# A change to a kernel

A Trainium2 kernel in raw Bass. Each change is traced through the code before it is run; then its result is given, and at the end why.

## The inputs

The reference program's inputs, by name, type and shape:

~~~text
L0_attn_x: float32 [1, 8192, 512]
L0_attn_W_in: float32 [2048, 512]
L0_attn_W_conv: float32 [1024, 1, 4]
L0_attn_W_xproj: float32 [64, 1024]
L0_attn_W_dt: float32 [1024, 32]
L0_attn_b_dt: float32 [1024]
L0_attn_A_log: float32 [1024, 16]
L0_attn_D: float32 [1024]
L0_attn_W_out: float32 [512, 1024]
L0_ffn_w_gate: float32 [1408, 512]
L0_ffn_w_up: float32 [1408, 512]
L0_ffn_w_down: float32 [512, 1408]
L0_c: float32 [1, 512]
L0_wmod: float32 [512, 3072]
~~~

## The kernel

This version passes the check below. Parts that the changes do not touch are left out, as marked.

~~~python
from contextlib import ExitStack
import concourse.bass as bass
from concourse import mybir
P = 128
F32 = mybir.dt.float32
F32R = mybir.dt.float32r
I32 = mybir.dt.int32
BF16 = mybir.dt.bfloat16
ALU = mybir.AluOpType
ACT = mybir.ActivationFunctionType
AX = mybir.AxisListType
LN_EPS = 1e-5
TILES = 2
T = TILES * P
GROUP = 4
SLOTS = 8
# ... lines 17 to 60 stand in the diff
    def shift(self, d):
        return Chunk(self.reg, self.off + d)
    def at(self, per, add=0):
        assert self.reg is None or per * self.off + add > 0
        return self.place(per, add)
    def place(self, per, add=0):
        static = per * self.off + add
        return static if self.reg is None else self.reg * (2 * per) + static
def wait(eng, sem, value):
# ... lines 70 to 88 stand in the diff
    NB = w_out.shape[1]
    DI = NB * P
    N = a_log.shape[2]
    KT = DM // P
    R = w_dt.shape[0]
    TAPS = w_conv.shape[2]
    NG = N // GROUP
    POS = NB * NG
    PAIRS = NB // 2
    CH = L // T
    assert CH % 2 == 0 and POS == 32 and 2 * N == 32 and R == 32
    ITEMS = work_items()
    BANK = {(k, a): b for k, a, _, b in ITEMS}
    SHIFT = {(k, a): s for k, a, s, _ in ITEMS}
    def uses(kind, arg, c):
        body = c.shift(-SHIFT[kind, arg])
        bank = BANK[kind, arg]
        peers = [(k, a, s) for k, a, s, b in ITEMS if b == bank]
        per, add = 0, 0
# ... lines 108 to 114 stand in the diff
            if (k, a) == (kind, arg):
                break
            if lo is None or 0 <= lo + s < CH:
                add += 1
        return add if lo is not None else body.at(per, add)
    stored = nc.dram_tensor("x_after_mamba", (L, DM), F32, kind="Internal").ap() if phases > 1 else out
    mod_rows = nc.dram_tensor("ffn_modulation", (3, DM), F32, kind="Internal").ap()
    keep = ExitStack()
    with keep:
        def exists_tile(t):
            return t.reg is not None or 0 <= t.off < L // P
# ... lines 126 to 132 left out
        with mamba:
# ... lines 134 to 146 left out
            with setup:
# ... lines 148 to 170 left out
                with nc.Block() as block:
                    @block.sync
                    def _(sp):
# ... lines 174 to 179 left out
                    def _(pool):
# ... lines 181 to 185 left out
                    def _(act):
# ... lines 187 to 193 left out
                    def _(pe):
# ... lines 195 to 209 left out
                    def _(dve):
# ... lines 211 to 230 left out
                        for ps, mag, sign in ((rows_ps[0], ga_mag, ga_sign), (rows_ps[3], gb_mag, gb_sign)):
                            dve.tensor_scalar(mag[:, :], mag[:, :], 0.25, None, ALU.max).then_inc(own, 1)
                            dve.tensor_scalar(sign[:, :], ps[:, :], 0.0, 2.0, ALU.is_ge, ALU.mult).then_inc(own, 1)
                        dve.wait_ge(own, 4)
                        dve.scalar_tensor_tensor(ga_mag[:, :], ga_sign[:, :], -1.0, ga_mag[:, :], ALU.add, ALU.mult).then_inc(own, 1)
                        dve.scalar_tensor_tensor(ffn_rows[:, 2, :], gb_sign[:, :], -1.0, gb_mag[:, :], ALU.add, ALU.mult).then_inc(rows_out, 1)
# ... lines 237 to 239 left out
            b_all = sb("b_all", [P, N, T])
            c_all = sb("c_all", [P, N, T])
# ... lines 242 to 245 left out
            xt = sb("xt", [P, TILES, DM])
            xr = sb("xr", [P, TILES, DM])
            sp_e = sb("sp_e", [P, 2, T])
            sp_s = sb("sp_s", [P, 2, T])
            delta = sb("delta", [P, 2, 2, T])
            du = sb("du", [P, 2, 2, T])
            ring = sb("ring", [P, SLOTS, GROUP, T])
# ... lines 253 to 263 left out
            x1_one = sb("x1_one", [P, 2])
            ps = lambda name, shape: mamba.enter_context(nc.psum_tensor(name, shape, F32))
            work_ps = [ps(f"work_ps{i}", [P, 2, T]) for i in range(4)]
            decay_ps = [ps(f"decay_ps{i}", [P, 2, T]) for i in range(2)]
            y_ps = [ps(f"y_ps{i}", [P, 2 * TILES, P])[:, 0:TILES, :] for i in range(2)]
            bank_ready = [sem(f"bank_ready{i}") for i in range(4)]
# ... lines 270 to 276 stand in the diff
                return decay_ps[(u // 2) % 2][:, u % 2, :]
            def delta_written(q, c):
                return bank_free[D_BANK], plus(uses("d", q, c), 1)
# ... lines 280 to 296 stand in the diff
            def token_rows(dram, c):
                return dram[bass.ds(c.place(T), T), :].rearrange("(s p) d -> p s d", p=P)
            with nc.Block() as block:
# ... lines 300 to 312 stand in the diff
                            sp.dma_start(token_rows(stored, last), xr[:, :, :]).then_inc(S["x1_saved"], 16)
                            if exists(c):
                                wait(sp, S["x1_saved"], last.at(16, 16))
                                sp.dma_start(xr[:, :, :], token_rows(x, c)).then_inc(S["xr_loaded"], 16)
                    each_body(Runner(sp, body))
                    sp.wait_ge(S["x1_saved"], 16 * CH)
                @block.gpsimd
                def _(pool):
                    def u_of(q, c):
                        wait(pool, S["xc_ready"], c.at(1, 1))
                        wait(pool, *delta_written(q, c))
# ... lines 324 to 345 stand in the diff
                @block.scalar
                def _(act):
                    def ln_seed(_, c):
                        wait(act, S["ln_ready"], c.at(3, 3))
                        act.activation(ln_a[:, :], ln_mv[:, :, 1], ACT.Ln, bias=eps[:, 0:1]).then_inc(S["seed_ready"], 1)
                        wait(act, S["seed_ready"], c.at(2, 1))
                        act.activation(ln_r0[:, :], ln_a[:, :], ACT.Exp, scale=-0.5).then_inc(S["seed_ready"], 1)
                    def ln_apply(_, c):
                        wait(act, S["ln_chain"], c.at(5, 5))
                        for s in range(TILES):
                            act.activation(xt[:, s, :], xt[:, s, :], ACT.Identity, bias=neg_mr[:, s:s + 1],
                                           scale=rstd[:, s:s + 1]).then_inc(S["xn_ready"], 1)
                    def h_out(half, c):
                        b = BANK["h", half]
                        wait(act, bank_ready[b], plus(uses("h", half, c), 1))
                        for i in range(2):
# ... lines 362 to 364 left out
                            op.then_inc(S["h_ready"], 1)
                        act.wait_ge(S["h_ready"], c.at(4, 2 * half + 2))
                        act.sem_inc(bank_free[b], 1)
                    def in_out(q, c):
                        b = BANK["i", q]
                        if q == 0:
                            wait(act, S["raw_ready"], c.at(PAIRS))
                            act.activation(raw[:, :, 0:TAPS - 1], raw[:, :, T:T + TAPS - 1], ACT.Copy).then_inc(S["halo_done"], 1)
                            wait(act, S["halo_done"], c.at(1, 1))
                        wait(act, bank_ready[b], plus(uses("i", q, c), 1))
                        act.activation(raw[:, 2 * q:2 * q + 2, TAPS - 1:], work_ps[b][:, :, :], ACT.Copy).then_inc(S["raw_ready"], 1)
                        wait(act, S["raw_ready"], c.at(PAIRS, q + 1))
                        act.sem_inc(bank_free[b], 1)
                    def pre_out(kind, dst):
                        def run(q, c):
                            b = BANK[kind, q]
                            wait(act, bank_ready[b], plus(uses(kind, q, c), 1))
                            act.activation(dst[c.parity][:, 2 * q:2 * q + 2, :], work_ps[b][:, :, :], ACT.Copy).then_inc(bank_free[b], 1)
                        return run
                    def silu(_, c):
                        for kind in "cz":
                            for q in range(PAIRS):
                                wait(act, bank_free[BANK[kind, q]], plus(uses(kind, q, c), 1))
# ... lines 388 to 390 left out
                    def x_out(_, c):
                        wait(act, bank_ready[D_BANK], plus(uses("x", 0, c), 1))
                        act.activation(dt_low[0:R, :], work_ps[D_BANK][2 * N:2 * N + R, 0, :], ACT.Copy).then_inc(S["dt_ready"], 1)
                        act.activation(bc_parts[0:2 * N, :], work_ps[D_BANK][0:2 * N, 0, :], ACT.Copy).then_inc(S["hi_ready"], 1)
                    def softplus(q, c):
                        n = 4 * q
                        v = work_ps[D_BANK]
                        wait(act, bank_ready[D_BANK], plus(uses("d", q, c), 1))
                        act.activation(sp_e[:, :, :], v[:, :, :], ACT.Abs).then_inc(S["sp_chain"], 1)
                        wait(act, S["sp_chain"], c.at(3 * PAIRS, 3 * q + 1))
                        act.activation(sp_e[:, :, :], sp_e[:, :, :], ACT.Exp, scale=-1.0).then_inc(S["sp_chain"], 1)
                        wait(act, S["sp_chain"], c.at(3 * PAIRS, 3 * q + 2))
                        act.activation(sp_s[:, :, :], sp_e[:, :, :], ACT.Identity, bias=one[:, 0:1]).then_inc(S["sp_chain"], 1)
                        wait(act, S["sp_chain"], c.at(3 * PAIRS, 3 * q + 3))
                        wait(act, S["u_ready"], c.at(PAIRS, q - 1))
                        act.activation(delta[:, q % 2, :, :], sp_s[:, :, :], ACT.Ln).then_inc(S["lnp_ready"], 1)
                    def y_out(j, c):
                        wait(act, S["sum_done"], c.at(POS, NG * (j + 1)))
                        wait(act, S["y_ready"], c.at(NB, j - 1))
                        act.activation(y_t[:, j % 2, :, :], y_ps[j % 2][:, :, :], ACT.Copy).then_inc(S["yt_ready"], 1)
                    def bcast_out(w, c):
                        b = BANK["b", w]
                        wait(act, bank_ready[b], plus(uses("b", w, c), 1))
                        n = 2 * w % N
                        if w < N // 2:
                            wait(act, S["ub_ready"], c.at(POS, -NG + n // GROUP + 1))
# ... lines 417 to 423 stand in the diff
                    HAVE = {"ln_seed": ln_seed, "ln_apply": ln_apply, "h_out": h_out, "in_out": in_out,
                            "conv_out": pre_out("c", xc), "z_out": pre_out("z", zs), "silu": silu, "x_out": x_out,
                            "softplus": softplus, "y_out": y_out, "bcast_out": bcast_out}
                    def body(c):
                        for pos in range(POS):
                            if exists(c):
                                j, g = divmod(pos, NG)
                                for i in range(GROUP):
                                    n = GROUP * g + i
                                    u = N * j + n
                                    if g == 0 and i == 0 and j % 2 == 0:
                                        wait(act, *delta_written(j // 2, c))
                                    if u % 2 == 0:
                                        wait(act, S["scan_done"], c.at(NB * N, u - DECAYS + 2))
                                    act.activation(unit_slot(u), delta[:, (j // 2) % 2, j % 2, :], ACT.Exp,
                                                   scale=rate[:, j, n:n + 1]).then_inc(S["decay_ready"], 1)
                            for step, arg, cc in steps(c, pos):
                                if step in HAVE:
                                    HAVE[step](arg, cc)
# ... lines 443 to 446 left out
                def _(dve):
                    def ln_stats(_, c):
                        wait(dve, S["x_loaded"], c.at(16, 16))
                        for s in range(TILES):
                            dve.bn_stats(ln_raw[:, s, :], xt[:, s, :]).then_inc(S["ln_ready"], 1)
                        wait(dve, S["ln_ready"], c.at(3, 2))
                        dve.sem_inc(S["held"], 1)
# ... lines 454 to 456 left out
                    def ln_newton(_, c):
                        wait(dve, S["seed_ready"], c.at(2, 2))
                        dve.tensor_tensor(ln_a[:, :], ln_r0[:, :], ln_r0[:, :], ALU.mult).then_inc(S["ln_chain"], 1)
                        wait(dve, S["ln_chain"], c.at(5, 1))
                        dve.scalar_tensor_tensor(ln_a[:, :], ln_mv[:, :, 1], LN_EPS, ln_a[:, :], ALU.add, ALU.mult).then_inc(S["ln_chain"], 1)
                        wait(dve, S["ln_chain"], c.at(5, 2))
                        dve.tensor_scalar(ln_a[:, :], ln_a[:, :], -0.5, 1.5, ALU.mult, ALU.add).then_inc(S["ln_chain"], 1)
                        wait(dve, S["ln_chain"], c.at(5, 3))
                        dve.tensor_tensor(rstd[:, :], ln_r0[:, :], ln_a[:, :], ALU.mult).then_inc(S["ln_chain"], 1)
                        wait(dve, S["ln_chain"], c.at(5, 4))
                        dve.scalar_tensor_tensor(neg_mr[:, :], ln_mv[:, :, 0], -1.0, rstd[:, :], ALU.mult, ALU.mult).then_inc(S["ln_chain"], 1)
                    def x_out(_, c):
                        wait(dve, S["hi_ready"], c.at(1, 1))
                        wait(dve, S["dt_ready"], c.at(1, 1))
                        dve.tensor_tensor(bc_parts[2 * N:4 * N, :], work_ps[D_BANK][0:2 * N, 0, :],
                                          bc_parts[0:2 * N, :].bitcast(F32), ALU.subtract).then_inc(bank_free[D_BANK], 1)
                    def delta_of(q, c):
                        wait(dve, S["lnp_ready"], c.at(PAIRS, q + 1))
                        dve.scalar_tensor_tensor(sp_e[:, :, :], sp_s[:, :, :], -1.0, sp_e[:, :, :], ALU.add,
                                                 ALU.subtract).then_inc(S["dl_chain"], 1)
                        wait(dve, S["dl_chain"], c.at(2 * PAIRS, 2 * q + 1))
                        d = delta[:, q % 2, :, :]
                        dve.tensor_tensor(d, d, sp_e[:, :, :], ALU.subtract).then_inc(S["dl_chain"], 1)
                        wait(dve, S["dl_chain"], c.at(2 * PAIRS, 2 * q + 2))
                        dve.scalar_tensor_tensor(d, work_ps[D_BANK][:, :, :], 0.0, d, ALU.max, ALU.add).then_inc(bank_free[D_BANK], 1)
                    def y_gate(j, c):
                        b = BANK["y", j]
                        y = xc[c.parity][:, j, :]
                        wait(dve, bank_ready[b], plus(uses("y", j, c), 1))
                        dve.scalar_tensor_tensor(y, y, dskip[:, j:j + 1], work_ps[b][:, 0, :], ALU.mult, ALU.add).then_inc(bank_free[b], 1)
                        wait(dve, bank_free[b], plus(uses("y", j, c), 1))
                        wait(dve, S["zs_ready"], c.at(1, 1))
                        dve.tensor_tensor(y, y, zs[c.parity][:, j, :], ALU.mult).then_inc(S["y_ready"], 1)
                    def residual(s, c):
                        wait(dve, bank_ready[D_BANK], plus(uses("o", s, c), 1))
                        wait(dve, S["xr_loaded"], c.at(16, 16))
                        flat = work_ps[D_BANK][:, :, :].rearrange("p a b -> p (a b)")
                        dve.tensor_tensor(xr[:, s, :], xr[:, s, :], flat, ALU.add).then_inc(bank_free[D_BANK], 1)
                        wait(dve, bank_free[D_BANK], plus(uses("o", s, c), 1))
                        dve.bn_stats(x1_raw[:, :], xr[:, s, :]).then_inc(S["x1_done"], 1)
                        wait(dve, S["x1_done"], c.at(2, s + 1))
                        dve.sem_inc(S["held"], 1)
                        dve.bn_aggr(x1_one[:, :], x1_raw[:, :]).then_inc(S["mv_chain"], 1)
                        wait(dve, S["mv_chain"], c.at(4, 2 * s + 1))
                        mv_flat = x1_mv[:, :, :].rearrange("p a b -> p (a b)")
                        dve.tensor_copy(mv_flat[:, bass.ds(c.place(2 * TILES, 2 * s), 2)], x1_one[:, :]).then_inc(S["mv_chain"], 1)
                    HAVE = {"ln_stats": ln_stats, "ln_newton": ln_newton, "x_out": x_out, "delta": delta_of,
                            "y_gate": y_gate, "residual": residual}
                    def scans(pos, c):
                        j, g = divmod(pos, NG)
                        wait(dve, S["ub_ready"], c.at(POS, pos + 1))
                        wait(dve, S["saved"], c.at(POS, pos - POS + 1))
                        for i in range(GROUP):
                            u = N * j + GROUP * g + i
                            line = ring[:, pos % SLOTS, i, :]
                            if u % 2 == 0:
                                wait(dve, S["decay_ready"], c.at(NB * N, u + 2))
                            dve.tensor_tensor_scan(line, unit_slot(u), line, state[:, j, GROUP * g + i:GROUP * g + i + 1],
                                                   ALU.mult, ALU.add).then_inc(S["scan_done"], 1)
                    def save_states(pos, c):
# ... lines 517 to 537 stand in the diff
                                if step in HAVE:
                                    HAVE[step](arg, cc)
                    dve.memset(state[:, :, :], 0.0).then_inc(S["cleared"], 1)
                    dve.memset(raw[:, :, T:T + TAPS - 1], 0.0).then_inc(S["cleared"], 1)
                    dve.memset(dt_low[R:R + 1, :], 1.0).then_inc(S["cleared"], 1)
                    dve.wait_ge(S["cleared"], 3)
                    each_body(Runner(dve, body))
                @block.tensor
                def _(pe):
                    def take(kind, arg, c):
                        b = BANK[kind, arg]
                        wait(pe, bank_free[b], uses(kind, arg, c))
                        return b, work_ps[b]
                    def h_turn(half, c):
# ... lines 552 to 557 left out
                        op.then_inc(bank_ready[b], 1)
                    def in_mm(kind, base):
                        def run(q, c):
                            wait(pe, S["h_ready"], c.at(4, 4))
# ... lines 562 to 567 left out
                            op.then_inc(bank_ready[b], 1)
                        return run
                    def conv_mm(q, c):
                        wait(pe, S["raw_ready"], c.at(PAIRS, q + 1))
# ... lines 572 to 576 left out
                        op.then_inc(bank_ready[b], 1)
                    def x_mm(_, c):
# ... lines 579 to 583 left out
                        op.then_inc(bank_ready[b], 1)
                    def dt_mm(q, c):
# ... lines 586 to 590 left out
                        op.then_inc(bank_ready[b], 1)
                    def bcast_mm(w, c):
                        wait(pe, bank_free[D_BANK], plus(uses("x", 0, c), 1))
                        b, dst = take("b", w, c)
                        for i in range(2):
                            row = 2 * w + i
                            op = pe.matmul(dst[:, i, :], pick[:, row:row + 1].to_broadcast((4 * N, P)), bc_parts[:, :],
                                           start=True, stop=True)
                        op.then_inc(bank_ready[b], 1)
                    def y_turn(j, c):
                        wait(pe, S["yt_ready"], c.at(NB, j + 1))
                        b, dst = take("y", j, c)
                        for s in range(TILES):
                            op = pe.transpose(dst[:, 0, s * P:(s + 1) * P], y_t[:, j % 2, s, :], ident[:, :])
                        op.then_inc(bank_ready[b], 1)
                    def proj_mm(arg, c):
                        s, half = arg
                        if half == 0:
                            wait(pe, S["y_ready"], c.at(NB, NB))
                            take("o", s, c)
                        flat = work_ps[D_BANK][:, :, :].rearrange("p a b -> p (a b)")
                        for j in range(half * NB // 2, (half + 1) * NB // 2):
                            op = pe.matmul(flat, xc[c.parity][:, j, s * P:(s + 1) * P], wout[:, j, :],
                                           start=(j == 0), stop=(j == NB - 1))
                        if half == 1:
                            op.then_inc(bank_ready[D_BANK], 1)
                    HAVE = {"h_turn": h_turn, "in_mm": in_mm("i", 0), "z_mm": in_mm("z", DI), "conv_mm": conv_mm, "x_mm": x_mm,
                            "dt_mm": dt_mm, "bcast_mm": bcast_mm, "y_turn": y_turn, "proj_mm": proj_mm}
                    def sum_states(pos, c):
# ... lines 620 to 626 stand in the diff
                                               is_transpose=True, start=(g == 0 and i == 0 and s == 0),
                                               stop=(g == NG - 1 and i == GROUP - 1 and s == TILES - 1), skip_group_check=True)
# ... lines 629 to 641 stand in the diff
        F = w_gate.shape[0]
        FT = F // P
        QB = 16
        HB, XB = F // QB, DM // QB
        NT = L // P
        CUTS = [(0, 512), (512, 512), (1024, F - 1024)]
        ROWS = [("up_gate", w_gate, r, 0) for r in range(FT)] + [("up_gate", w_up, r, 1) for r in range(FT)]
# ... lines 649 to 653 left out
        with ffn:
# ... lines 655 to 699 left out
            with prep:
# ... lines 701 to 710 left out
                def target(piece, part):
                    r, k, n = piece
                    kind, _, tile, which = ROWS[r]
# ... lines 714 to 717 left out
                def done(r):
                    return len([p for p in pieces if p[0] <= r])
                Q_OPS = 10
                with nc.Block() as block:
                    @block.sync
                    def _(sp):
# ... lines 724 to 731 left out
                    def _(dve):
# ... lines 733 to 738 left out
                        for r, (kind, _, tile, _) in enumerate(ROWS):
                            n = width(r)
                            nb = n // QB
                            src, v, step = wrow[r % 2][:, 0:n], wq[r % 2][:, 0:n], hstep[:, 0:n]
# ... lines 743 to 778 left out
                    def _(pe):
# ... lines 780 to 787 left out
                    def _(act):
# ... lines 789 to 795 left out
            with main:
# ... lines 797 to 820 left out
                with nc.Block() as block:
                    @block.sync
                    def _(sp):
                        def body(t):
                            ahead, before = t.shift(2), t.shift(-1)
                            if exists_tile(ahead):
                                wait(sp, S["xn_ready"], ahead.at(1, -1))
                                sp.dma_start(xa[:, ahead.parity, :], rows(stored, ahead)).then_inc(xa_loaded[ahead.parity], 16)
                            if exists_tile(t):
                                if t.reg is not None or t.off >= 2:
                                    sp.wait_ge(out_saved[t.parity], pair(t, -1))
                                sp.dma_start(xres[:, t.parity, :], rows(stored, t)).then_inc(xres_loaded[t.parity], 16)
                            if exists_tile(before):
                                wait(sp, S["out_ready"], before.at(1, 1))
                                sp.dma_start(rows(out, before), xres[:, before.parity, :]).then_inc(out_saved[before.parity], 16)
# ... lines 836 to 839 left out
                    def _(act):
# ... lines 841 to 850 left out
                        def body(t):
                            ahead, before = t.shift(1), t.shift(-1)
                            if exists_tile(t.shift(2)):
                                norm(t.shift(2))
                            if exists_tile(t):
                                silu_gate(t, 0)
                                silu_gate(t, 1)
                            if exists_tile(before):
                                for i, (k, n) in enumerate(TURNS):
                                    wait(act, S["h_turned"], before.at(3, i + 1))
                                    act.activation(hh[0][:, k:k + n, :], turn_ps[i][:, 0:n, :], ACT.Copy).then_inc(S["h_hi"], 1)
                            if exists_tile(t):
                                silu_gate(t, 2)
                            if exists_tile(ahead):
                                wait(act, S["x_turned"], ahead.at(1, 1))
                                act.activation(hx[0][:, :, :], turn_ps[0][:, :, :], ACT.Copy).then_inc(S["x_hi"], 1)
                        every_tile(act, body)
                    @block.gpsimd
                    def _(pool):
                        def body(t):
                            ahead, before = t.shift(2), t.shift(-1)
                            if exists_tile(before):
                                wait(pool, S["hq_chain"], before.at(3, 3))
                                wait(pool, S["h_turned"], before.at(3))
                                pool.tensor_tensor(blocks(hq[:, :]), blocks(hid[:, before.parity, :]), spread(qinv, HB),
                                                   ALU.mult).then_inc(S["hx_ready"], 1)
                            if exists_tile(ahead):
                                h = hn[:, ahead.parity, :]
                                wait(pool, S["xn_ready"], ahead.at(1, 1))
                                pool.tensor_tensor(h, h, scale_row[:, :], ALU.mult).then_inc(S["aff_ready"], 1)
                                wait(pool, S["aff_ready"], ahead.at(2, 1))
                                pool.tensor_tensor(h, h, shift_row[:, :], ALU.add).then_inc(S["aff_ready"], 1)
                        every_tile(pool, body)
                    @block.vector
                    def _(dve):
# ... lines 886 to 932 left out
                        def body(t):
                            ahead, before = t.shift(1), t.shift(-1)
                            if exists_tile(before):
                                hidden_scales(before)
                            if exists_tile(t):
                                product(t, 0)
                            if exists_tile(before):
                                hidden_round(before)
                            if exists_tile(t):
                                product(t, 1)
                            if exists_tile(ahead):
                                quantise_x(ahead)
                            if exists_tile(before):
                                for i, (k, n) in enumerate(TURNS):
                                    wait(dve, S["h_hi"], before.at(3, i + 1))
                                    dve.tensor_tensor(hh[1][:, k:k + n, :], turn_ps[i][:, 0:n, :], hh[0][:, k:k + n, :].bitcast(F32),
                                                      ALU.subtract).then_inc(S["h_lo"], 1)
                            if exists_tile(t):
                                product(t, 2)
                            if exists_tile(ahead):
                                wait(dve, S["x_hi"], ahead.at(1, 1))
                                dve.tensor_tensor(hx[1][:, :, :], turn_ps[0][:, :, :], hx[0][:, :, :].bitcast(F32),
                                                  ALU.subtract).then_inc(S["x_lo"], 1)
                            if exists_tile(before):
                                dve.wait_ge(xres_loaded[before.parity], pair(before))
                                wait(dve, S["down_done"], before.at(1, 1))
                                r = xres[:, before.parity, :]
                                dve.tensor_tensor(r, r, down_ps[:, :], ALU.add).then_inc(S["out_ready"], 1)
                        every_tile(dve, body)
                    @block.tensor
                    def _(pe):
# ... lines 964 to 975 left out
                        def turn_hidden(t):
                            wait(pe, S["hs_ready"], t.at(7, 7))
                            for i, (k, n) in enumerate(TURNS):
                                wait(pe, S["h_lo"], t.at(3, i - 2))
                                if i == 0:
                                    ahead = t.shift(1) if exists_tile(t.shift(1)) else t
# ... lines 982 to 997 left out
                        def body(t):
                            ahead, before = t.shift(1), t.shift(-1)
                            if exists_tile(t):
                                up_gate(t, 0)
                                up_gate(t, 1)
                            if exists_tile(before):
                                turn_hidden(before)
                            if exists_tile(t):
                                up_gate(t, 2)
                            if exists_tile(ahead):
                                turn_x(ahead)
                            if exists_tile(before):
                                down(before)
                        every_tile(pe, body)
def kernel(**inputs):
# ... lines 1013 to 1017 left out
    DM = f["L0_attn_x"].shape[2]
    R = f["L0_attn_W_dt"].shape[1]
# ... lines 1020 to 1047 left out
~~~

## The check

Each version is built for the chip and then run in the instruction-level simulator with its race detector on. The run must end, and the outputs must be finite and agree with the reference within bounds. A version can fail by a data race, a semaphore race, a deadlock, NaN or inf, wrong values, a read of memory that it has not written, or a refusal by the build. The simulator fills memory that was never written with NaN and refuses most reads of bytes that still belong to an earlier tile. The race detector takes semaphore waits and drains, with what follows from them, as order. Queue order serves between TensorE's matmuls and transposes, except in the row-tile case below; on another engine it does not order a compute instruction's write after an earlier compute instruction's read, whatever the distance. It also counts as data races, when nothing orders them, two engines on one PSUM bank and 32-partition quadrant, reads included; two matmuls from different row tiles of one tiling mode into one bank and quadrant; and two Pool instructions in which different Q7 cores both read or both write the same 16 partitions, the cores being counted from each operand's start partition. A wait on an engine's compute instruction covers its earlier compute instructions. Most reads of SBUF or PSUM bytes last written under another tensor's name are refused, padding included.

## Change 1, to the kernel above

~~~diff
--- before.py
+++ after.py
@@ -17,44 +17,43 @@
 DECAYS = 4
 D_BANK = 3
 STEPS = {
-    0: [("ln_stats", 0, 1), ("bcast_mm", 8, 0), ("bcast_mm", 9, 0), ("bcast_out", 8, 0), ("bcast_out", 9, 0),
-        ("y_gate", 6, -1)],
-    1: [("ln_seed", 0, 1), ("bcast_mm", 10, 0), ("bcast_mm", 11, 0), ("bcast_out", 10, 0), ("bcast_out", 11, 0),
-        ("dt_mm", 1, 0)],
-    2: [("ln_newton", 0, 1), ("bcast_mm", 12, 0), ("bcast_mm", 13, 0), ("bcast_out", 12, 0), ("bcast_out", 13, 0),
-        ("softplus", 1, 0), ("y_out", 7, -1)],
-    3: [("ln_apply", 0, 1), ("bcast_mm", 14, 0), ("bcast_mm", 15, 0), ("bcast_out", 14, 0), ("bcast_out", 15, 0),
-        ("delta", 1, 0), ("y_turn", 7, -1)],
-    4: [("y_gate", 7, -1), ("h_turn", 0, 1), ("h_turn", 1, 1)],
-    5: [("h_out", 0, 1), ("h_out", 1, 1), ("proj_mm", (0, 0), -1)],
-    6: [("in_mm", 0, 1), ("y_out", 0, 0)],
-    7: [("in_out", 0, 1), ("y_turn", 0, 0), ("proj_mm", (0, 1), -1)],
-    8: [("residual", 0, -1), ("y_gate", 0, 0), ("in_mm", 1, 1)],
-    9: [("in_out", 1, 1), ("proj_mm", (1, 0), -1)],
-    10: [("proj_mm", (1, 1), -1), ("y_out", 1, 0)],
-    11: [("residual", 1, -1), ("y_turn", 1, 0), ("conv_mm", 0, 1)],
-    12: [("conv_out", 0, 1), ("y_gate", 1, 0), ("dt_mm", 2, 0), ("in_mm", 2, 1)],
-    13: [("in_out", 2, 1), ("z_mm", 0, 1), ("softplus", 2, 0)],
-    14: [("z_out", 0, 1), ("conv_mm", 1, 1), ("delta", 2, 0), ("y_out", 2, 0)],
-    15: [("conv_out", 1, 1), ("y_turn", 2, 0), ("in_mm", 3, 1)],
-    16: [("in_out", 3, 1), ("y_gate", 2, 0), ("z_mm", 1, 1)],
-    17: [("z_out", 1, 1), ("conv_mm", 2, 1), ("dt_mm", 3, 0)],
-    18: [("conv_out", 2, 1), ("z_mm", 2, 1), ("softplus", 3, 0), ("y_out", 3, 0)],
-    19: [("z_out", 2, 1), ("y_turn", 3, 0), ("conv_mm", 3, 1), ("delta", 3, 0)],
-    20: [("conv_out", 3, 1), ("y_gate", 3, 0), ("z_mm", 3, 1)],
-    21: [("z_out", 3, 1)],
-    22: [("silu", 0, 1), ("y_out", 4, 0)],
-    23: [("y_turn", 4, 0)],
-    24: [("y_gate", 4, 0), ("x_mm", 0, 1)],
-    25: [("x_out", 0, 1)],
-    26: [("dt_mm", 0, 1), ("y_out", 5, 0)],
-    27: [("softplus", 0, 1), ("y_turn", 5, 0), ("bcast_mm", 0, 1), ("bcast_mm", 1, 1)],
-    28: [("delta", 0, 1), ("y_gate", 5, 0), ("bcast_out", 0, 1), ("bcast_out", 1, 1),
-         ("bcast_mm", 2, 1), ("bcast_mm", 3, 1)],
-    29: [("bcast_out", 2, 1), ("bcast_out", 3, 1), ("bcast_mm", 4, 1), ("bcast_mm", 5, 1)],
-    30: [("bcast_out", 4, 1), ("bcast_out", 5, 1), ("bcast_mm", 6, 1), ("bcast_mm", 7, 1), ("y_out", 6, 0)],
-    31: [("bcast_out", 6, 1), ("bcast_out", 7, 1), ("y_turn", 6, 0)],
+    0: [("bcast_out", 8, 0), ("bcast_out", 9, 0), ("bcast_mm", 10, 0), ("bcast_mm", 11, 0), ("y_turn", 6, -1)],
+    1: [("y_gate", 6, -1), ("bcast_out", 10, 0), ("bcast_out", 11, 0), ("bcast_mm", 12, 0), ("bcast_mm", 13, 0),
+        ("in_mm", 0, 1)],
+    2: [("bcast_out", 12, 0), ("bcast_out", 13, 0), ("dt_mm", 1, 0), ("bcast_mm", 14, 0), ("bcast_mm", 15, 0)],
+    3: [("bcast_out", 14, 0), ("bcast_out", 15, 0), ("in_out", 0, 1), ("softplus", 1, 0), ("y_out", 7, -1), ("in_mm", 1, 1)],
+    4: [("delta", 1, 0), ("y_turn", 7, -1), ("in_mm", 2, 1)],
+    5: [("in_out", 1, 1), ("y_gate", 7, -1)],
+    6: [("in_out", 2, 1), ("proj_mm", (0, 0), -1)],
+    7: [("proj_mm", (0, 1), -1), ("y_out", 0, 0), ("in_mm", 3, 1)],
+    8: [("residual", 0, -1), ("dt_mm", 2, 0), ("y_turn", 0, 0)],
+    9: [("softplus", 2, 0), ("y_gate", 0, 0), ("in_out", 3, 1), ("conv_mm", 0, 1)],
+    10: [("delta", 2, 0)],
+    11: [("conv_out", 0, 1), ("proj_mm", (1, 0), -1), ("y_out", 1, 0)],
+    12: [("proj_mm", (1, 1), -1), ("y_turn", 1, 0), ("conv_mm", 1, 1)],
+    13: [("residual", 1, -1), ("y_gate", 1, 0)],
+    14: [("conv_out", 1, 1), ("z_mm", 0, 1)],
+    15: [("conv_mm", 2, 1), ("y_out", 2, 0)],
+    16: [("z_out", 0, 1), ("dt_mm", 3, 0), ("y_turn", 2, 0)],
+    17: [("conv_out", 2, 1), ("softplus", 3, 0), ("y_gate", 2, 0), ("conv_mm", 3, 1), ("ln_stats", 0, 2)],
+    18: [("delta", 3, 0), ("z_mm", 1, 1), ("ln_seed", 0, 2)],
+    19: [("conv_out", 3, 1), ("y_out", 3, 0), ("z_mm", 2, 1), ("ln_newton", 0, 2)],
+    20: [("z_out", 1, 1), ("y_turn", 3, 0), ("z_mm", 3, 1), ("ln_apply", 0, 2)],
+    21: [("z_out", 2, 1), ("y_gate", 3, 0)],
+    22: [("z_out", 3, 1), ("silu", 0, 1)],
+    23: [("y_out", 4, 0), ("x_mm", 0, 1)],
+    24: [("x_out", 0, 1), ("y_turn", 4, 0), ("h_turn", 0, 2), ("h_turn", 1, 2)],
+    25: [("y_gate", 4, 0), ("h_out", 0, 2), ("dt_mm", 0, 1)],
+    26: [("softplus", 0, 1), ("h_out", 1, 2)],
+    27: [("delta", 0, 1), ("y_out", 5, 0), ("bcast_mm", 0, 1), ("bcast_mm", 1, 1)],
+    28: [("bcast_out", 0, 1), ("bcast_out", 1, 1), ("y_turn", 5, 0), ("bcast_mm", 2, 1), ("bcast_mm", 3, 1)],
+    29: [("y_gate", 5, 0), ("bcast_out", 2, 1), ("bcast_out", 3, 1), ("bcast_mm", 4, 1), ("bcast_mm", 5, 1)],
+    30: [("bcast_out", 4, 1), ("bcast_out", 5, 1), ("bcast_mm", 6, 1), ("bcast_mm", 7, 1)],
+    31: [("bcast_out", 6, 1), ("bcast_out", 7, 1), ("y_out", 6, 0), ("bcast_mm", 8, 1), ("bcast_mm", 9, 1)],
 }
+LEAD = 3
+POOL_LAG = 5
+POOL_C = (1, 4, 7, 9, 12, 15, 17, 20, 23, 25, 28, 31)
 class Chunk:
     def __init__(self, reg, off):
         self.reg, self.off, self.parity = reg, off, off % 2
@@ -70,19 +69,21 @@
     if not isinstance(value, int) or value > 0:
         eng.wait_ge(sem, value)
 def work_items():
-    kinds = {"bcast_mm": "b", "y_turn": "y", "h_turn": "h", "in_mm": "i", "conv_mm": "c", "z_mm": "z",
-             "dt_mm": "d", "x_mm": "x", "proj_mm": "o"}
-    items, turn = [], 0
-    for pos in range(32):
-        for step, arg, shift in STEPS[pos]:
-            if step not in kinds or (step == "proj_mm" and arg[1]):
-                continue
-            if step in ("dt_mm", "x_mm", "proj_mm"):
-                bank = D_BANK
-            else:
-                bank, turn = turn % 3, turn + 1
-            items.append((kinds[step], arg[0] if step == "proj_mm" else arg, shift, bank))
-    return items
+    readers = {"bcast_mm": "bcast_out", "y_turn": "y_gate", "h_turn": "h_out", "in_mm": "in_out", "conv_mm": "conv_out",
+               "z_mm": "z_out", "dt_mm": None, "x_mm": None, "proj_mm": None}
+    letter = {"bcast_mm": "b", "y_turn": "y", "h_turn": "h", "in_mm": "i", "conv_mm": "c", "z_mm": "z",
+              "dt_mm": "d", "x_mm": "x", "proj_mm": "o"}
+    order = [(pos, step) for pos in range(32) for step in STEPS[pos]]
+    first = next(i for i, (pos, _) in enumerate(order) if pos == 23)
+    free, held, bank_of = [0, 1, 2], {}, {}
+    for _, (step, arg, _) in order[first:] + order[:first]:
+        if (step, arg) in held:
+            free.append(held.pop((step, arg)))
+        if readers.get(step):
+            bank_of[step, arg] = held[readers[step], arg] = free.pop(0)
+    assert not held
+    return [(letter[step], arg[0] if step == "proj_mm" else arg, shift, bank_of.get((step, arg), D_BANK))
+            for _, (step, arg, shift) in order if step in readers and not (step == "proj_mm" and arg[1])]
 def adaln_block(nc, x, w_in, w_conv, w_x, w_dt, b_dt, a_log, d_skip, w_out, w_gate, w_up, w_down, c_vec, w_mod, out,
                 phases=2):
     L, DM = x.shape
@@ -108,7 +109,7 @@
         lo = body.off if body.reg is None else None
         for k, a, s in peers:
             if lo is not None:
-                add += max(0, {1: min(lo + 1, CH), 0: min(lo, CH), -1: lo - 1}[s])
+                add += min(max(lo + s, 0), CH)
             else:
                 per, add = per + 1, add + s
         for k, a, s in peers:
@@ -270,7 +271,7 @@
             bank_free = [sem(f"bank_free{i}") for i in range(4)]
             names = ("x_loaded xr_loaded x1_saved cleared ln_ready seed_ready ln_chain xn_ready h_ready halo_done raw_ready "
                      "pre_ready xc_ready zs_ready dt_ready hi_ready sp_chain s_ready lnp_ready dl_chain "
-                     "b_ready c_ready1 u_ready ub_ready decay_ready scan_done saved prod_ready sum_done yt_ready "
+                     "b_ready c_ready1 u_ready ub_ready decay_ready scan_done saved prod_dve prod_pool sum_done yt_ready "
                      "y_ready mv_chain x1_done held").split()
             S = {n: sem(n) for n in names}
             def unit_slot(u):
@@ -280,17 +281,29 @@
             def plus(v, d):
                 return v + d
             def each_body(run):
-                run.body(Chunk(None, -1))
-                run.body(Chunk(None, 0))
-                with run.eng.Fori(0, (CH - 2) // 2) as i:
+                for c in (-2, -1, 0):
+                    run.body(Chunk(None, c))
+                with run.eng.Fori(0, (CH - 4) // 2) as i:
                     run.body(Chunk(i, 1))
                     run.body(Chunk(i, 2))
-                run.body(Chunk(None, CH - 1))
-                run.body(Chunk(None, CH))
+                for c in range(CH - 3, CH + 1):
+                    run.body(Chunk(None, c))
             def exists(c):
                 return c.reg is not None or 0 <= c.off < CH
             def steps(c, pos):
                 return [(step, arg, c.shift(d)) for step, arg, d in STEPS[pos] if exists(c.shift(d))]
+            def product_done(pos, c):
+                on_pool = pos in POOL_C
+                mine = [p for p in range(POS) if (p in POOL_C) == on_pool]
+                return S["prod_pool" if on_pool else "prod_dve"], c.at(len(mine), mine.index(pos) + 1)
+            def times_c(eng, pos, c):
+                j, g = divmod(pos, NG)
+                if j == 0:
+                    wait(eng, S["c_ready1"], c.at(N // 2, 2 * g + 2))
+                wait(eng, S["saved"], c.at(POS, pos + 1))
+                slot = ring[:, pos % SLOTS, :, :]
+                eng.tensor_tensor(slot, slot, c_all[:, GROUP * g:GROUP * (g + 1), :],
+                                  ALU.mult).then_inc(product_done(pos, c)[0], 1)
             class Runner:
                 def __init__(self, eng, body):
                     self.eng, self.body = eng, body
@@ -300,13 +313,12 @@
                 @block.sync
                 def _(sp):
                     def body(c):
+                        ahead = c.shift(2)
+                        if exists(ahead):
+                            wait(sp, S["h_ready"], ahead.at(4))
+                            sp.dma_start(xt[:, :, :], token_rows(x, ahead)).then_inc(S["x_loaded"], 16)
                         if c.reg is None and c.off == -1:
-                            sp.dma_start(xt[:, :, :], token_rows(x, Chunk(None, 0))).then_inc(S["x_loaded"], 16)
                             sp.dma_start(xr[:, :, :], token_rows(x, Chunk(None, 0))).then_inc(S["xr_loaded"], 16)
-                            return
-                        if exists(c) and exists(c.shift(1)):
-                            wait(sp, S["h_ready"], c.at(4, 4))
-                            sp.dma_start(xt[:, :, :], token_rows(x, c.shift(1))).then_inc(S["x_loaded"], 16)
                         last = c.shift(-1)
                         if exists(last):
                             wait(sp, S["x1_done"], last.at(2, 2))
@@ -324,22 +336,25 @@
                         wait(pool, S["ub_ready"], c.at(POS, NG * 2 * (q - 1)))
                         pool.tensor_tensor(du[:, q % 2, :, :], delta[:, q % 2, :, :], xc[c.parity][:, 2 * q:2 * q + 2, :],
                                            ALU.mult).then_inc(S["u_ready"], 1)
+                    def times_b(pos, c):
+                        j, g = divmod(pos, NG)
+                        if g == 0 and j % 2 == 0:
+                            wait(pool, S["u_ready"], c.at(PAIRS, j // 2 + 1))
+                        if j == 0:
+                            wait(pool, S["b_ready"], c.at(N // 2, 2 * g + 2))
+                        wait(pool, S["sum_done"], c.at(POS, pos - SLOTS + 1))
+                        pool.tensor_tensor(ring[:, pos % SLOTS, :, :],
+                                           du[:, (j // 2) % 2, j % 2, :].unsqueeze(1).to_broadcast((P, GROUP, T)),
+                                           b_all[:, GROUP * g:GROUP * (g + 1), :], ALU.mult).then_inc(S["ub_ready"], 1)
                     def body(c):
-                        if exists(c):
-                            for j in range(NB):
-                                for g in range(NG):
-                                    k = NG * j + g
-                                    if g == 0 and j % 2 == 0:
-                                        wait(pool, S["u_ready"], c.at(PAIRS, j // 2 + 1))
-                                    if j == 0:
-                                        wait(pool, S["b_ready"], c.at(N // 2, 2 * g + 2))
-                                    wait(pool, S["sum_done"], c.at(POS, k - SLOTS + 1))
-                                    pool.tensor_tensor(
-                                        ring[:, k % SLOTS, :, :],
-                                        du[:, (j // 2) % 2, j % 2, :].unsqueeze(1).to_broadcast((P, GROUP, T)),
-                                        b_all[:, GROUP * g:GROUP * (g + 1), :], ALU.mult).then_inc(S["ub_ready"], 1)
-                                    if j % 2 == 1 and j < NB - 1 and g == 2:
-                                        u_of((j + 1) // 2, c)
+                        for pos in range(POS):
+                            if exists(c):
+                                times_b(pos, c)
+                            done, cc = (pos - POOL_LAG, c) if pos >= POOL_LAG else (POS + pos - POOL_LAG, c.shift(-1))
+                            if exists(cc) and done in POOL_C:
+                                times_c(pool, done, cc)
+                            if exists(c) and pos in (7, 15, 23):
+                                u_of(pos // 8 + 1, c)
                         if exists(c.shift(1)):
                             u_of(0, c.shift(1))
                     each_body(Runner(pool, body))
@@ -417,7 +432,8 @@
                             act.activation(b_all[:, n:n + 2, :], work_ps[b][:, :, :], ACT.Copy).then_inc(S["b_ready"], 1)
                             wait(act, S["b_ready"], c.at(N // 2, w + 1))
                         else:
-                            wait(act, S["prod_ready"], c.at(POS, -NG + n // GROUP + 1))
+                            if c.reg is not None or c.off > 0:
+                                wait(act, *product_done(POS - NG + n // GROUP, c.shift(-1)))
                             act.activation(c_all[:, n:n + 2, :], work_ps[b][:, :, :], ACT.Copy).then_inc(S["c_ready1"], 1)
                             wait(act, S["c_ready1"], c.at(N // 2, w - N // 2 + 1))
                         act.sem_inc(bank_free[b], 1)
@@ -517,21 +533,14 @@
                         j, g = divmod(pos, NG)
                         wait(dve, S["scan_done"], c.at(NB * N, GROUP * (pos + 1)))
                         dve.tensor_copy(state[:, j, GROUP * g:GROUP * (g + 1)], ring[:, pos % SLOTS, :, T - 1]).then_inc(S["saved"], 1)
-                    def times_c(pos, c):
-                        j, g = divmod(pos, NG)
-                        if j == 0:
-                            wait(dve, S["c_ready1"], c.at(N // 2, 2 * g + 2))
-                        wait(dve, S["saved"], c.at(POS, pos + 1))
-                        slot = ring[:, pos % SLOTS, :, :]
-                        dve.tensor_tensor(slot, slot, c_all[:, GROUP * g:GROUP * (g + 1), :], ALU.mult).then_inc(S["prod_ready"], 1)
                     def body(c):
                         for pos in range(POS):
                             if exists(c):
                                 scans(pos, c)
-                            if pos == 0 and exists(c.shift(-1)):
-                                times_c(POS - 1, c.shift(-1))
-                            if pos > 0 and exists(c):
-                                times_c(pos - 1, c)
+                            if pos == 0 and exists(c.shift(-1)) and POS - 1 not in POOL_C:
+                                times_c(dve, POS - 1, c.shift(-1))
+                            if pos > 0 and exists(c) and pos - 1 not in POOL_C:
+                                times_c(dve, pos - 1, c)
                             if exists(c):
                                 save_states(pos, c)
                             for step, arg, cc in steps(c, pos):
@@ -620,7 +629,7 @@
                         j, g = divmod(pos, NG)
                         if g == 0:
                             wait(pe, S["yt_ready"], c.at(NB, j - 1))
-                        wait(pe, S["prod_ready"], c.at(POS, pos + 1))
+                        wait(pe, *product_done(pos, c))
                         for i in range(GROUP):
                             for s in range(TILES):
                                 op = pe.matmul(y_ps[j % 2][:, s, :], ring[:, pos % SLOTS, i, s * P:(s + 1) * P], ident[:, :],
@@ -629,13 +638,13 @@
                         op.then_inc(S["sum_done"], 1)
                     def body(c):
                         for pos in range(POS):
+                            if pos < LEAD and exists(c.shift(-1)):
+                                sum_states(POS - LEAD + pos, c.shift(-1))
+                            if pos >= LEAD and exists(c):
+                                sum_states(pos - LEAD, c)
                             for step, arg, cc in steps(c, pos):
                                 if step in HAVE:
                                     HAVE[step](arg, cc)
-                            if pos < 2 and exists(c.shift(-1)):
-                                sum_states(POS - 2 + pos, c.shift(-1))
-                            if pos >= 2 and exists(c):
-                                sum_states(pos - 2, c)
                     each_body(Runner(pe, body))
         if phases == 1:
             return
~~~

### Trace

1. The diff, hunk by hunk.
 - STEPS is rewritten. LayerNorm and `h_turn` move to shift 2, and conv, projection and broadcast steps change positions. It touches the four `work_ps` banks, `xc`, `zs`, `raw`, `b_all`, `c_all`. LEAD, POOL_LAG and POOL_C are new.
 - `work_items` hands out banks 0 to 2 by a free list.
 - `uses` counts earlier uses with a clamp.
 - `prod_ready` splits into `prod_dve` and `prod_pool`.
 - `each_body` runs bodies from -2, loops over CH-4, and has four tail bodies. `product_done` and a shared `times_c` are added.
 - The sync body loads `xt` two chunks ahead.
 - Pool runs `times_b` and lagged `times_c` on `ring`.
 - `bcast_out` waits through `product_done`.
 - DVE keeps only products outside POOL_C.
 - PE waits through `product_done`, and sums three positions late, before its steps.

2. Does the free list ever pop from empty? The walk starts at pos 23 with [0,1,2].
 - Pos 24 gives y4, h0, h1 the banks 0, 1, 2. Pos 25 and 26 return all three.
 - Pos 28 leaves the list empty, and so does pos 0 after b10 to bank 2, b11 to bank 0 and y6 to bank 1.
 - Pos 1 frees bank 1 through `y_gate` 6, then 2 and 0, and hands out 1, 2, 0 (b12, b13, `in_mm` 0).
 - Pos 4 gives y7 bank 2 and `in_mm` 2 bank 0. Pos 9 gives `conv_mm` 0 bank 0, and pos 20 ends empty after y3 and z3.
 - Pos 21 and 22 return the rest. No pop meets an empty list and `assert not held` is satisfied.

3. Do the counts in `uses` match the bodies? Before static body lo, a kind with shift s has served chunks 0 to lo-1+s, which is `min(max(lo + s, 0), CH)`. At lo=-1, s=2 gives 1, since body -2 served chunk 0. In the loop, lo+s equals per=1, add=s, and lo runs from 1 to CH-4, so no clamp is active. The body list -2..0, then 1..CH-4, then CH-3..CH covers every chunk once. Closed.

4. Does the `xt` load overtake a reader? `wait(sp, S["h_ready"], ahead.at(4))` for chunk k needs 4k increments, that is both `h_out` halves of chunk k-1. Each `h_out` waits `bank_ready` from its `h_turn`, which comes after `ln_apply`. So the last reads of `xt` are finished. For k=0 the value is 0 and no wait is issued. Closed.

5. Can the product split deadlock at the seam between bodies? ACT at pos 0 runs `bcast_out` 8, with n=0, and waits for product 28 of the previous chunk.
 - 28 is in POOL_C, and Pool issues it at pos 1 (28+5-32), after `times_b(1)`, which needs `sum_done` through pos 25 of the previous chunk. PE has passed that in the body before.
 - `bcast_out` 14 and 15 (n=12, 14) need product 31, which Pool issues at pos 4 after `times_b(4)`. That needs sum 28, which PE reaches at pos 31 of the body before.
 - PE at pos 2 sums 31 and waits for the same product, which does not need that sum.
 - DVE at pos 4 runs `times_c(3)`, which waits `c_ready1` 8 from `bcast_out` 15. That follows Pool pos 4, which needs only `saved` 32 of the old chunk. No cycle is found.

6. Does the split count order products? Twelve positions are Pool's and twenty DVE's. `product_done(28)` gives `mine.index(28)+1` = 11 of 12. Each semaphore is raised by one engine in order, so a threshold names one increment. Ring slot reuse waits `sum_done` for pos-8, and PE sums only after the product. Closed.

7. The two-deep buffers come next. `pre_out` writes `dst[c.parity][:, 2 * q:2 * q + 2, :]`, and for `xc` the conv steps have shift 1. In body c, `conv_out` 0 writes `xc[(c+1)%2]`, rows 0 and 1. The projection has shift -1 and reads `xc[(c-1)%2]`, the same buffer. Is the projection's last read finished before `conv_out` 0 writes?
 - `proj_mm` (1,0) is at pos 11, after `conv_out` 0 in that list, and (1,1) is at pos 12.
 - (1,0) reads `xc[c.parity][:, j, s * P:(s + 1) * P]` for the lower half of j, beginning with j=0 and 1, at s=1, columns 128 to 255. `conv_out` 0 writes all T=256 columns of j=0 and 1. The bytes overlap.

8. Which waits stand before that write? `conv_out` has one: `wait(act, bank_ready[b], plus(uses(kind, q, c), 1))`, raised by `conv_mm` 0. PE issues `conv_mm` 0 at pos 9, two positions before `proj_mm` (1,0). In the old table `proj_mm` (1,1) stood at pos 10 and `conv_mm` 0 at pos 11, so that wait covered the projection. Now it covers only (0,0) and (0,1), at pos 6 and 7. The left-out lines of `conv_mm` sit before its increment, so a wait there also precedes (1,0) on PE.

9. Is there an indirect order through ACT's other waits?
 - By pos 11 ACT has waited on `scan_done` up to 4·11+2-4+2 = 44, so on DVE scans through pos 10.
 - Those need `ub_ready` from Pool, whose `times_b(10)` needs `sum_done` through pos 2. PE made that sum at pos 5.
 - `softplus` 2 at pos 9 waits `dt_mm` 2, at PE pos 8. `in_out` 3 waits `in_mm` 3, at pos 7.
 - DVE's `residual` 0 at pos 8 waits `proj_mm` (0,1). `residual` 1, which waits for (1,1), is at pos 13.
 Every chain ends at PE pos 9 or earlier, and PE's (1,0) is issued later. PE's own sum 8 at pos 11 even waits for a DVE product before (1,0). Nothing orders the ACT write after the PE read.

10. Is it exercised? Body 1 has chunk 0's projection and chunk 2's `conv_out`, both on parity 0. Chunk 2 exists wherever CH is at least 4, which the loop count (CH-4)//2 supposes. The Trainium skill's overview says that engines run in parallel and synchronise only through semaphores, so this is an unordered write against a read.

11. Other double buffers, briefly. `conv_out` 1 at pos 14 waits `conv_mm` 1, issued on PE after (1,1) in pos 12, so it is ordered. `z_out` at pos 16 writes `zs[(c+1)%2]`, last read by `y_gate` 7 at pos 5. (0,0) waits `y_ready` 8 and precedes `z_mm` 0 on PE, so it is ordered. `x_out` at pos 24 rewrites `bc_parts` after `bcast_mm` 15 at pos 2, and `x_mm` follows that on PE.

12. Forecast: banks, counts and the product split hold up. The early `conv_mm` 0 lets ACT overwrite `xc` rows 0 and 1 that `proj_mm` (1,0) still has to read, with no semaphore between them. Wrong values could follow too, but the unordered pair is present on every schedule, so a data race is expected first.

Verdict before the run: it fails with a data race (chance of passing: 4 in 100).

### Result

The version failed with a data race.

~~~text
RaceCondition: Single-core race (core 0)
READ(xc0) without proper synchronization with prior op WRITE(xc0) which is Activation instruction #313, but this READ is only synchronized with Activation instructions through #308.
Prior Instruction I-2007 : ACT Activation wait:S[bank_ready0]>=R[Activation_tmp_2004] out=[dt.float32@xc0_set:[[2048, 128], [1, 512]]] in=[dt.float32@work_ps0_set:[[512, 128], [1, 512]], 0, 1, 0] func=ActivationFunctionType.Copy  update:S[bank_free0]++1
Current Instruction I-8574 :  PE Matmult wait:S[bank_free3]>=R[PE_tmp_8571] out=[dt.float32@work_ps3_set:[[512, 128], [1, 512]]] in=[dt.float32@wout_set:[[4096, 128], [1, 512]], dt.float32@xc0_set+128:[[2048, 128], [1, 128]]] start_tensor_calc=True stop_tensor_calc=False tile_size=(128, 128) tile_position=(0, 0) 
~~~

## Trying a fix

Steps 7 to 10 found this fault. Activation #313, I-2007, is `conv_out` 0 from `work_ps0` into xc0; I-8574 is `proj_mm` (1, 0), j=0, at offset 128, synchronised only through #308. The repair must hold the write until `proj_mm` (1, 1) has finished.

~~~diff
--- before.py
+++ after.py
@@ -394,4 +394,6 @@
                         def run(q, c):
                             b = BANK[kind, q]
+                            if kind == "c" and q == 0 and (c.reg is not None or c.off > 1):
+                                wait(act, bank_ready[D_BANK], plus(uses("o", 1, c.shift(-2)), 1))
                             wait(act, bank_ready[b], plus(uses(kind, q, c), 1))
                             act.activation(dst[c.parity][:, 2 * q:2 * q + 2, :], work_ps[b][:, :, :], ACT.Copy).then_inc(bank_free[b], 1)
~~~

ACT now waits for the projection two chunks back, whose body in `uses` is the one that `conv_out` runs in. Chunks 0 and 1 have no such projection and skip the wait. The new risk is a deadlock: PE reaches (1, 1) after sum 9, which needs Pool's product at position 14, sum 7 and `saved` 10, none of them behind ACT's stop at position 11. A second race hidden by the first is the remaining doubt. Chance of passing: 84 in 100.

The patched version passed the check.

The pass confirms that ordering `conv_out` 0 behind the projection closes the race and that the new wait does not deadlock; the patched version was not run on a chip. It cures the fault. The try says that the repair "must hold the write until `proj_mm` (1, 1) has finished". Of the two second-half-tile steps, (1, 0) and (1, 1), only (1, 0) reads j=0 and 1, but the semaphore rises at (1, 1), so that overlap is given up. The "sum 7" of the try is a count: `times_b(14)` waits `sum_done` for seven sums, so for positions 0 to 6.

## Why change 1 failed

The rule is the check's: a semaphore wait on an engine's compute instruction covers that engine's earlier compute instructions, and none later. In the kernel before, `proj_mm` (1,1) at pos 10 preceded `conv_mm` 0 at pos 11, which protected the same lines. A chip could be harmed too (not run): the Trainium skill's architecture page says engines run in parallel and unsynchronised access is a real hazard, and the projection could read a later chunk's convolution.

The trace in hindsight. Steps 7 to 9 decided it and hold. Recounted and holding too: the bank walk of step 2, 11 of 12, 44 scans, sum 2 at PE pos 5.

Step 5 is false in "needs only `saved` 32": Pool's `times_b(4)` also waits `sum_done` for position 28, as the step itself says earlier. No cycle follows from it.

Step 4 rests on left-out lines of `h_turn` for its place after `ln_apply`. No second fault was named, and none showed. The patched version keeps the change's table, bank walk, counts and product split as they were, so its pass bears out the forecast that these hold up under the check.

To carry over. When a schedule table moves steps between positions, find for each write into a parity buffer the last reader of that buffer's previous chunk. Check that the reader, if it is a compute instruction, is still issued, on the same engine, before a compute instruction whose semaphore the writer waits on, or that another wait, a drain or a chain of them orders the write after it.
